# First whole-network kernel in raw Bass: group norm, deformable convolution, four-layer linear attention and expert-choice FFN, with hand-placed semaphores over five engines

A Trainium2 kernel in raw Bass, reviewed for correctness before it was run.

## The reference

~~~python
import numpy as np
import jax
import jax.numpy as jnp
def _softmax(x, axis=-1):
    return jax.nn.softmax(x, axis=axis)
def _gelu(x):
    return jax.nn.gelu(x, approximate=True)
def _silu(x):
    return jax.nn.silu(x)
def _sigmoid(x):
    return jax.nn.sigmoid(x)
def _layernorm(x, axis=-1, eps=1e-05):
    m = jnp.mean(x, axis=axis, keepdims=True)
    v = jnp.var(x, axis=axis, keepdims=True)
    return (x - m) / jnp.sqrt(v + eps)
def _scatter_add(tgt, idx, src, axis=0):
    return tgt.at[idx].add(src)
def _segment_sum(src, seg, n):
    return jax.ops.segment_sum(src, seg, n)
kernel_name = 'mk_conv_attn_hybrid_d2_conv_nchw128_r4_524494'
def setup_inputs(seed: int=0):
    np.random.seed(seed)
    _w = jnp.asarray
    def _rec_inputs():
        import jax
        import jax.numpy as jnp
        _gk = jax.random.key(seed)
        x = -0.0002928 + 1 * jax.random.normal(jax.random.fold_in(_gk, 1), (8, 32, 16, 16), jnp.float32)
        return x
    x = _rec_inputs()
    def _L0_conv_setup():
        import jax, jax.numpy as jnp
        from jax import lax
        import numpy as np
        K = 3
        STRIDE = 1
        PAD = 1
        DIL = 1
        def _deform_conv(x, w_off, b_off, w_dcn):
            B, C, H, W = x.shape
            Ho = (H + 2 * PAD - DIL * (K - 1) - 1) // STRIDE + 1
            Wo = (W + 2 * PAD - DIL * (K - 1) - 1) // STRIDE + 1
            KK = K * K
            offset = lax.conv_general_dilated(x, w_off, window_strides=(STRIDE, STRIDE), padding=[(PAD, PAD), (PAD, PAD)], rhs_dilation=(DIL, DIL), dimension_numbers=('NCHW', 'OIHW', 'NCHW'))
            offset = offset + b_off[None, :, None, None]
            off = offset.reshape(B, KK, 2, Ho, Wo)
            dy, dx = (off[:, :, 0], off[:, :, 1])
            ky, kx = jnp.meshgrid(jnp.arange(K), jnp.arange(K), indexing='ij')
            ky = (ky.reshape(-1) * DIL).astype(x.dtype)
            kx = (kx.reshape(-1) * DIL).astype(x.dtype)
            base_y = (jnp.arange(Ho) * STRIDE - PAD).astype(x.dtype)[None, :, None] + ky[:, None, None]
            base_x = (jnp.arange(Wo) * STRIDE - PAD).astype(x.dtype)[None, None, :] + kx[:, None, None]
            y = base_y[None] + dy
            xc = base_x[None] + dx
            y0 = jnp.floor(y)
            x0 = jnp.floor(xc)
            wy = y - y0
            wx = xc - x0
            y0i = y0.astype(jnp.int32)
            x0i = x0.astype(jnp.int32)
            def sample_one(xb, y0i, x0i, wy, wx):
                xf = xb.reshape(C, H * W)
                def corner(iy, ix):
                    valid = (iy >= 0) & (iy < H) & (ix >= 0) & (ix < W)
                    idx = jnp.clip(iy, 0, H - 1) * W + jnp.clip(ix, 0, W - 1)
                    v = jnp.take(xf, idx.reshape(-1), axis=1).reshape(C, KK, Ho, Wo)
                    return v * valid[None].astype(xb.dtype)
                v00 = corner(y0i, x0i)
                v01 = corner(y0i, x0i + 1)
                v10 = corner(y0i + 1, x0i)
                v11 = corner(y0i + 1, x0i + 1)
                return v00 * (1 - wy) * (1 - wx) + v01 * (1 - wy) * wx + v10 * wy * (1 - wx) + v11 * wy * wx
            sampled = jax.vmap(sample_one)(x, y0i, x0i, wy, wx)
            w = w_dcn.reshape(w_dcn.shape[0], C, KK)
            return jnp.einsum('bckhw,ock->bohw', sampled, w)
        key = jax.random.key(seed)
        k1, k2, k3, k4 = jax.random.split(key, 4)
        B, C, H, W, Co = (8, 32, 16, 16, 32)
        x = jax.random.normal(k1, (B, C, H, W), jnp.float32)
        w_off = jax.random.normal(k2, (2 * K * K, C, K, K), jnp.float32) * 0.01
        b_off = jax.random.normal(k3, (2 * K * K,), jnp.float32) * 0.01
        w_dcn = jax.random.normal(k4, (Co, C, K, K), jnp.float32) * (1.0 / np.sqrt(C * K * K))
        return {'x': x, 'w_off': w_off, 'b_off': b_off, 'w_dcn': w_dcn}
    _L0_conv_all = _L0_conv_setup()
    _L0_conv_in = {k: v for k, v in _L0_conv_all.items() if k in ('w_off', 'b_off', 'w_dcn')}
    del _L0_conv_all
    def _L1_attn_setup():
        import jax, jax.numpy as jnp
        import numpy as np
        B, N, D = (8, 512, 32)
        N_LAYER, N_HEAD = (4, 8)
        PARAMS_STD = 0.05
        def _attention(V, Q, Z):
            n = Z.shape[1]
            Attn = jnp.einsum('bni,ij,bmj->bnm', Z, Q, Z)
            values = jnp.einsum('ij,bnj->bni', V, Z)
            return jnp.einsum('bnm,bmi->bni', Attn, values) / n
        key = jax.random.key(seed)
        kz, kv, kq = jax.random.split(key, 3)
        Z = jax.random.normal(kz, (B, N, D), dtype=jnp.float32)
        v_matrix = PARAMS_STD * jax.random.normal(kv, (N_LAYER, N_HEAD, 1, D, D), dtype=jnp.float32)
        q_matrix = PARAMS_STD * jax.random.normal(kq, (N_LAYER, N_HEAD, 1, D, D), dtype=jnp.float32)
        return {'Z': Z, 'v_matrix': v_matrix, 'q_matrix': q_matrix}
    _L1_attn_all = _L1_attn_setup()
    _L1_attn_in = {k: v for k, v in _L1_attn_all.items() if k in ('v_matrix', 'q_matrix')}
    del _L1_attn_all
    def _L1_ffn_setup():
        import jax, jax.numpy as jnp
        import numpy as np
        B, S, D, E, H, O, K = (128, 512, 32, 16, 128, 32, 8)
        key = jax.random.key(seed)
        k0, k1, k2, k3 = jax.random.split(key, 4)
        x = jax.random.normal(k0, (B, S, D), dtype=jnp.float32)
        gate_w = jax.random.normal(k1, (E, D), dtype=jnp.float32) * (1.0 / np.sqrt(D))
        gate_b = jnp.zeros((E,), dtype=jnp.float32)
        weight1 = jax.random.uniform(k2, (E, D + 1, H), dtype=jnp.float32, minval=-1.0, maxval=1.0) * (1.0 / np.sqrt(D + 1))
        weight2 = jax.random.uniform(k3, (E, H + 1, O), dtype=jnp.float32, minval=-1.0, maxval=1.0) * (1.0 / np.sqrt(H + 1))
        return {'x': x, 'gate_w': gate_w, 'gate_b': gate_b, 'weight1': weight1, 'weight2': weight2}
    _L1_ffn_all = _L1_ffn_setup()
    _L1_ffn_in = {k: v for k, v in _L1_ffn_all.items() if k in ('gate_w', 'gate_b', 'weight1', 'weight2')}
    del _L1_ffn_all
    return {'x': x, 'L0_conv_w_off': _L0_conv_in['w_off'], 'L0_conv_b_off': _L0_conv_in['b_off'], 'L0_conv_w_dcn': _L0_conv_in['w_dcn'], 'L1_attn_v_matrix': _L1_attn_in['v_matrix'], 'L1_attn_q_matrix': _L1_attn_in['q_matrix'], 'L1_ffn_gate_w': _L1_ffn_in['gate_w'], 'L1_ffn_gate_b': _L1_ffn_in['gate_b'], 'L1_ffn_weight1': _L1_ffn_in['weight1'], 'L1_ffn_weight2': _L1_ffn_in['weight2']}
def reference(x, L0_conv_w_off, L0_conv_b_off, L0_conv_w_dcn, L1_attn_v_matrix, L1_attn_q_matrix, L1_ffn_gate_w, L1_ffn_gate_b, L1_ffn_weight1, L1_ffn_weight2):
    import jax
    import jax.numpy as jnp
    def _L0_conv_ref(x, w_off, b_off, w_dcn):
        import jax, jax.numpy as jnp
        from jax import lax
        import numpy as np
        K = 3
        STRIDE = 1
        PAD = 1
        DIL = 1
        def _deform_conv(x, w_off, b_off, w_dcn):
            B, C, H, W = x.shape
            Ho = (H + 2 * PAD - DIL * (K - 1) - 1) // STRIDE + 1
            Wo = (W + 2 * PAD - DIL * (K - 1) - 1) // STRIDE + 1
            KK = K * K
            offset = lax.conv_general_dilated(x, w_off, window_strides=(STRIDE, STRIDE), padding=[(PAD, PAD), (PAD, PAD)], rhs_dilation=(DIL, DIL), dimension_numbers=('NCHW', 'OIHW', 'NCHW'))
            offset = offset + b_off[None, :, None, None]
            off = offset.reshape(B, KK, 2, Ho, Wo)
            dy, dx = (off[:, :, 0], off[:, :, 1])
            ky, kx = jnp.meshgrid(jnp.arange(K), jnp.arange(K), indexing='ij')
            ky = (ky.reshape(-1) * DIL).astype(x.dtype)
            kx = (kx.reshape(-1) * DIL).astype(x.dtype)
            base_y = (jnp.arange(Ho) * STRIDE - PAD).astype(x.dtype)[None, :, None] + ky[:, None, None]
            base_x = (jnp.arange(Wo) * STRIDE - PAD).astype(x.dtype)[None, None, :] + kx[:, None, None]
            y = base_y[None] + dy
            xc = base_x[None] + dx
            y0 = jnp.floor(y)
            x0 = jnp.floor(xc)
            wy = y - y0
            wx = xc - x0
            y0i = y0.astype(jnp.int32)
            x0i = x0.astype(jnp.int32)
            def sample_one(xb, y0i, x0i, wy, wx):
                xf = xb.reshape(C, H * W)
                def corner(iy, ix):
                    valid = (iy >= 0) & (iy < H) & (ix >= 0) & (ix < W)
                    idx = jnp.clip(iy, 0, H - 1) * W + jnp.clip(ix, 0, W - 1)
                    v = jnp.take(xf, idx.reshape(-1), axis=1).reshape(C, KK, Ho, Wo)
                    return v * valid[None].astype(xb.dtype)
                v00 = corner(y0i, x0i)
                v01 = corner(y0i, x0i + 1)
                v10 = corner(y0i + 1, x0i)
                v11 = corner(y0i + 1, x0i + 1)
                return v00 * (1 - wy) * (1 - wx) + v01 * (1 - wy) * wx + v10 * wy * (1 - wx) + v11 * wy * wx
            sampled = jax.vmap(sample_one)(x, y0i, x0i, wy, wx)
            w = w_dcn.reshape(w_dcn.shape[0], C, KK)
            return jnp.einsum('bckhw,ock->bohw', sampled, w)
        return _deform_conv(x, w_off, b_off, w_dcn)
    def _L1_attn_ref(Z, v_matrix, q_matrix):
        import jax, jax.numpy as jnp
        import numpy as np
        B, N, D = (8, 512, 32)
        N_LAYER, N_HEAD = (4, 8)
        PARAMS_STD = 0.05
        def _attention(V, Q, Z):
            n = Z.shape[1]
            Attn = jnp.einsum('bni,ij,bmj->bnm', Z, Q, Z)
            values = jnp.einsum('ij,bnj->bni', V, Z)
            return jnp.einsum('bnm,bmi->bni', Attn, values) / n
        n_layer, n_head = (v_matrix.shape[0], v_matrix.shape[1])
        for i in range(n_layer):
            Zi = Z
            residues = jnp.zeros_like(Zi)
            for j in range(n_head):
                Vij = v_matrix[i, j, 0]
                Qij = q_matrix[i, j, 0]
                residues = residues + _attention(Vij, Qij, Zi)
            Z = Zi + residues / n_head
        return Z
    def _L1_ffn_ref(x, gate_w, gate_b, weight1, weight2):
        import jax, jax.numpy as jnp
        import numpy as np
        B, S, D, E, H, O, K = (128, 512, 32, 16, 128, 32, 8)
        Bn, Sn, Dn = x.shape
        logits = jnp.einsum('bsd,ed->bse', x, gate_w) + gate_b
        probs = jax.nn.softmax(logits, axis=1)
        vals, idx = jax.lax.top_k(probs.transpose(0, 2, 1), K)
        topv = vals.transpose(0, 2, 1)
        topi = idx.transpose(0, 2, 1)
        flat_idx = topi.reshape(Bn, K * E)
        gathered = jnp.take_along_axis(x, flat_idx[:, :, None], axis=1)
        gathered = gathered.reshape(Bn, K, E, Dn)
        pooled = jnp.einsum('bked,bke->bed', gathered, topv)
        ones = jnp.ones((E, Bn, 1), dtype=x.dtype)
        h = jnp.concatenate([pooled.transpose(1, 0, 2), ones], axis=-1)
        h = jax.nn.gelu(jnp.einsum('ebd,edh->ebh', h, weight1), approximate=False)
        h = jnp.concatenate([h, ones], axis=-1)
        out = jnp.einsum('ebh,eho->ebo', h, weight2)
        out = out.transpose(1, 0, 2)
        weighted = jnp.einsum('beo,bke->bkeo', out, topv).reshape(Bn, K * E, O)
        outputs = jnp.zeros((Bn, Sn, O), dtype=x.dtype)
        outputs = outputs.at[jnp.arange(Bn)[:, None], flat_idx].add(weighted)
        return outputs
    def _gn(v, G=32, eps=1e-05):
        B_, C_, H_, W_ = v.shape
        g = v.reshape(B_, G, C_ // G, H_, W_)
        m = jnp.mean(g, axis=(2, 3, 4), keepdims=True)
        s = jnp.var(g, axis=(2, 3, 4), keepdims=True)
        return ((g - m) / jnp.sqrt(s + eps)).reshape(v.shape)
    def _ln_c(v, eps=1e-06):
        m = jnp.mean(v, axis=1, keepdims=True)
        s = jnp.var(v, axis=1, keepdims=True)
        return (v - m) / jnp.sqrt(s + eps)
    def _ln_t(v, eps=1e-05):
        m = jnp.mean(v, axis=-1, keepdims=True)
        s = jnp.var(v, axis=-1, keepdims=True)
        return (v - m) / jnp.sqrt(s + eps)
    def _to_tokens(v):
        B_, C_, H_, W_ = v.shape
        return v.reshape(B_, C_, H_ * W_).transpose(0, 2, 1)
    def _from_tokens(t, like):
        B_, C_, H_, W_ = like.shape
        return t.transpose(0, 2, 1).reshape(B_, C_, H_, W_)
    x = x + _L0_conv_ref(_gn(x), L0_conv_w_off, L0_conv_b_off, L0_conv_w_dcn)
    t = _to_tokens(x)
    t = t + _L1_attn_ref(_ln_t(t), L1_attn_v_matrix, L1_attn_q_matrix)
    t = t + _L1_ffn_ref(_ln_t(t), L1_ffn_gate_w, L1_ffn_gate_b, L1_ffn_weight1, L1_ffn_weight2)
    x = _from_tokens(t, x)
    return x
_drawn_inputs = setup_inputs
def setup_inputs(seed=0):
    import zlib
    import numpy as np
    out = dict(_drawn_inputs(seed))
    spreads = {'L1_ffn_gate_b': (0.0, 0.8)}
    factors = {'L0_conv_b_off': 4.851, 'L1_ffn_gate_w': 8.0, 'L1_ffn_weight1': 8.0, 'L1_ffn_weight2': 8.0}
    for name, (base, spread) in spreads.items():
        noise = np.random.default_rng([zlib.crc32(name.encode()), seed]).standard_normal(out[name].shape)
        drawn = base * np.exp(spread * noise) if base else spread * noise
        out[name] = jnp.asarray(drawn.astype(out[name].dtype))
    for name, factor in factors.items():
        out[name] = (out[name] * factor).astype(out[name].dtype)
    return out
~~~

## The kernel

A first version; none has passed the check yet.

The kernel computes the whole block in one launch, with eight images held as two groups of four on 128 partitions. Bilinear sampling is written as products of hat functions, which PE transposes into sampling matrices and multiplies with the normalised image. Attention is reduced to a chain of 32x32 maps driven by the Gram matrix, so tokens are touched only at the start and the end. Expert routing uses top-8, match-replace and a mask, and gather and scatter become matmuls with the routing matrix.

~~~python
from contextlib import ExitStack
import numpy as np
import concourse.bass as bass
from concourse import mybir
F32 = mybir.dt.float32
ACT = mybir.ActivationFunctionType
ALU = mybir.AluOpType
AX = mybir.AxisListType
B, C, H, W = 8, 32, 16, 16
T = H * W
TAPS, KS = 9, 3
LAYERS, HEADS = 4, 8
E, HID, TOPK = 16, 128, 8
GN_EPS = LN_EPS = 1e-5
P = 128
GB = P // C
G = B // GB
PAIRS = GB // 2
BR = 4
BLOCKS = H // BR
BP = BR * W
UNITS = PAIRS * BLOCKS
WR = P // W
DENSE_ROWS = (0, WR)
LOCAL_ROWS = tuple(min(max(BR * j - 2, 0), H - WR) for j in range(BLOCKS))
NW = len(LOCAL_ROWS)
OC = 2 * TAPS
RING = 3
def constants():
    p = np.arange(P)
    img, ch = p // C, p % C
    t = {}
    t["identity"] = np.eye(P)
    t["same_image"] = (img[:, None] == img[None, :])
    sel = np.zeros((P, GB, OC))
    for b in range(GB):
        sel[b * OC + np.arange(OC), b, np.arange(OC)] = 1
    t["pick_offsets"] = sel
    row_in_block, col = (p % BP) // W, p % W
    k = np.arange(TAPS)
    x = col[:, None] + (k % KS - 1)[None]
    t["dx_base"] = x[:, :, None] - np.arange(W)
    y = row_in_block[:, None, None] + BR * np.arange(BLOCKS)[None, :, None] + (k // KS - 1)[None, None]
    t["dy_local"] = y[..., None] - (np.array(LOCAL_ROWS)[None, :, None, None] + np.arange(WR))
    t["dy_dense"] = y[..., None] - np.arange(H)
    t["layer_identity"] = (ch[:, None] == np.arange(C))
    t["image_expert"] = np.repeat(img[:, None] == np.arange(GB), E, axis=1)
    t["spread"] = (ch[:, None] == ch[None, :])
    t["quarter"] = (img[:, None] == np.arange(GB))
    t["own_expert"] = (p % E)[:, None] == np.arange(E)
    t["own_image"] = (p // E % GB)[:, None] == np.arange(GB)
    t["expert_columns"] = np.zeros((P, P))
    t["expert_columns"][:E] = np.arange(E)[:, None] == (p % E)[None]
    return {n: np.ascontiguousarray(a.reshape(P, -1).astype(np.float32)) for n, a in t.items()}
FIRST = ("identity", "pick_offsets")
def build(nc, ap, modes=("dense", "dense")):
    consts = constants()
    first_w = sum(consts[n].shape[1] for n in FIRST)
    all_w = sum(a.shape[1] for a in consts.values())
    with ExitStack() as ctx:
        def sb(name, shape):
            return ctx.enter_context(nc.sbuf_tensor(name, shape, F32))
        def sem(name):
            return ctx.enter_context(nc.semaphore(name))
        table = sb("table", [P, all_w])
        at = {}
        o = 0
        for n in list(FIRST) + [n for n in consts if n not in FIRST]:
            at[n] = table[:, o:o + consts[n].shape[1]]
            o += consts[n].shape[1]
        ident = at["identity"]
        same_image3 = at["same_image"].rearrange("p (b c) -> p b c", b=GB)
        x_in = [sb(f"x_in{g}", [P, T]) for g in range(G)]
        w_off = sb("w_off", [P, TAPS, GB * OC])
        b_off = sb("b_off", [P, 1])
        w_k47 = sb("w_k47", [P, 2, C])
        w_k8 = sb("w_k8", [P, P])
        q_t = sb("q_t", [P, LAYERS, HEADS * C])
        v_t = sb("v_t", [P, LAYERS, HEADS, C])
        gate_w = sb("gate_w", [P, GB * E])
        gate_b = sb("gate_b", [P, 1])
        w1 = sb("w1", [P, E // 4, HID])
        b1 = sb("b1", [E, HID])
        w2 = sb("w2", [P, E, C])
        b2 = sb("b2", [P, C])
        gn_stats = sb("gn_stats", [P, G, 6])
        gn_mv = sb("gn_mv", [P, G, 2])
        gn_r = sb("gn_r", [P, G, 5])
        gn_pad = [sb(f"gn_pad{g}", [P, H + 2, W + 2]) for g in range(G)]
        gn = [sb(f"gn{g}", [P, T]) for g in range(G)]
        gn_t = [sb(f"gn_t{g}", [P, NW, P]) for g in range(G)]
        off = [sb(f"off{g}", [GB * OC, T]) for g in range(G)]
        off_t = [sb(f"off_t{g}", [P, UNITS, TAPS, 2]) for g in range(G)]
        hat_y = sb("hat_y", [P, 2, BLOCKS * TAPS * H])
        hat_x = sb("hat_x", [P, 2, BLOCKS * TAPS * W])
        hats = sb("hats", [P, 2, TAPS * T])
        wts = sb("wts", [P, 2, BLOCKS * TAPS * 2 * P])
        samp = sb("samp", [P, 2, 2, T])
        samp8 = sb("samp8", [P, T])
        x1 = [sb(f"x1_{g}", [P, T]) for g in range(G)]
        ln_c = [sb(f"ln_c{g}", [P, T]) for g in range(G)]
        ln_sq = [sb(f"ln_sq{g}", [P, T]) for g in range(G)]
        ln_s = [sb(f"ln_s{g}", [P, 2, 7, 2 * GB]) for g in range(G)]
        z_t = [[sb(f"z_t{n}_{g}", [P, 2, P]) for g in range(G)] for n in range(2)]
        z = [[sb(f"z{n}_{g}", [P, T]) for g in range(G)] for n in range(2)]
        gram = [sb(f"gram{g}", [P, P]) for g in range(G)]
        qg = [sb(f"qg{g}", [P, HEADS * C]) for g in range(G)]
        step = [sb(f"step{g}", [P, C]) for g in range(G)]
        step_d = [sb(f"step_d{g}", [P, P]) for g in range(G)]
        ga_m = [sb(f"ga_m{g}", [P, 2, C]) for g in range(G)]
        map_d = [sb(f"map_d{g}", [P, P]) for g in range(G)]
        x2 = [sb(f"x2_{g}", [P, T]) for g in range(G)]
        logit = sb("logit", [P, T])
        logit_r = sb("logit_r", [P, T])
        top = sb("top", [P, TOPK])
        neg_max = sb("neg_max", [P, 1])
        prob = sb("prob", [P, T])
        prob_s = sb("prob_s", [P, 2])
        chosen = sb("chosen", [P, T])
        route = sb("route", [P, T])
        route_t = sb("route_t", [P, 2, P])
        pool_d = sb("pool_d", [P, G, GB * E])
        pool_e = sb("pool_e", [P, G * GB, E])
        hid = sb("hid", [P, P])
        ex_all = sb("ex_all", [P, E, C])
        ex = sb("ex", [P, C])
        ex_b = sb("ex_b", [P, C])
        ex_d = sb("ex_d", [P, GB, C])
        y = [sb(f"y{g}", [P, T]) for g in range(G)]
        bank = [ctx.enter_context(nc.psum_tensor(f"bank{i}", [P, 512], F32)) for i in range(8)]
        ring = bank[:RING]
        smp_ps = [bank[3], bank[4]]
        s8_ps = bank[5]
        conv_ps = bank[6]
        misc = bank[7]
        s = {n: sem(n) for n in (
            "x0_in", "x1_in", "tab0_in", "tab1_in", "woff_in", "wk_in", "qv_in", "ffn_in",
            "pad_set", "gn_var", "gn_std", "gn_done", "off_mm", "off_done", "gnt_mm", "gnt_done",
            "offt_mm", "offt_done", "dist", "absd", "hat", "prod", "evac", "smp_mm", "smp_done", "co_mm", "tr_bank",
            "s8_done", "conv_mm", "x1_done",
            "ln_tr", "ln_c", "ln_sq", "ln_var", "ln_std", "zt_done", "z_tr", "z_done",
            "gram_mm", "gram_done", "qg_mm", "qg_done", "st_mm", "st_done", "std_done",
            "ga_mm", "ga_done", "gm_mm", "gm_done", "map_mm", "map_done", "att_mm", "x2_done",
            "lg_mm", "lg_done", "top_done", "prob_done", "route_done", "rt_mm", "rt_done",
            "pl_mm", "pl_done", "sp_mm", "sp_done", "hid_mm", "hid_done", "ex_mm", "ex_done",
            "y_mm", "y_done", "out_done", "dve", "act")}
        block = ctx.enter_context(nc.Block())
        def windows(mode, j):
            return (j,) if mode == "local" else (0, NW - 1)
        def wcount(g):
            return len(windows(modes[g], 0))
        def bank0(g, pr):
            per = TAPS * BLOCKS // 4
            return sum(per * PAIRS * wcount(i) for i in range(g)) + per * wcount(g) * pr
        def banks_upto(g, pr, j):
            n = TAPS * wcount(g) * (j + 1)
            return bank0(g, pr) + -(-n // 4)
        def unit(u):
            return u // UNITS, u // BLOCKS % PAIRS, u % BLOCKS
        @block.sync
        def _(sp):
            sp.dma_start(x_in[0][:], ap["x"][0]).then_inc(s["x0_in"], 16)
            sp.dma_start(table[:, :first_w], ap["table"][:, :first_w]).then_inc(s["tab0_in"], 16)
            sp.dma_start(x_in[1][:], ap["x"][1]).then_inc(s["x1_in"], 16)
            sp.dma_start(table[:, first_w:], ap["table"][:, first_w:]).then_inc(s["tab1_in"], 16)
            sp.dma_start(w_k47[:], ap["w_k47"]).then_inc(s["wk_in"], 16)
            sp.dma_start(w_k8[:], ap["w_k8"]).then_inc(s["wk_in"], 16)
            sp.dma_start(q_t[:], ap["q_t"]).then_inc(s["qv_in"], 16)
            sp.dma_start(v_t[:], ap["v_t"]).then_inc(s["qv_in"], 16)
            sp.dma_start(gate_w[:], ap["gate_w"]).then_inc(s["ffn_in"], 16)
            sp.dma_start(gate_b[:], ap["gate_b"]).then_inc(s["ffn_in"], 16)
            sp.dma_start(w1[:], ap["w1"]).then_inc(s["ffn_in"], 16)
            sp.dma_start(b1[:], ap["b1"]).then_inc(s["ffn_in"], 16)
            sp.dma_start(w2[:], ap["w2"]).then_inc(s["ffn_in"], 16)
            sp.dma_start(b2[:], ap["b2"]).then_inc(s["ffn_in"], 16)
            for g in range(G):
                sp.wait_ge(s["y_done"], g + 1)
                sp.dma_start(ap["out"][g], y[g][:]).then_inc(s["out_done"], 16)
            sp.wait_ge(s["out_done"], 16 * G)
        FFN_IN = 16 * 6
        @block.gpsimd
        def _(pool):
            for g in range(G):
                pool.memset(gn_pad[g][:], 0.0).then_inc(s["pad_set"], 1)
        @block.vector
        def _(dve):
            count = [0]
            def link(ins):
                count[0] += 1
                ins.then_inc(s["dve"], 1)
                dve.wait_ge(s["dve"], count[0])
            def newton(r, v, tmp, final, signal):
                link(dve.scalar_tensor_tensor(out=tmp, in0=r, scalar=-0.5, in1=r, op0=ALU.mult, op1=ALU.mult))
                link(dve.tensor_tensor(tmp, tmp, v, ALU.mult))
                ins = dve.scalar_tensor_tensor(out=final, in0=tmp, scalar=1.5, in1=r, op0=ALU.add, op1=ALU.mult)
                link(ins) if signal is None else ins.then_inc(signal, 1)
            def group_norm(g):
                dve.wait_ge(s["x0_in"] if g == 0 else s["x1_in"], 16)
                link(dve.bn_stats(gn_stats[:, g, :], x_in[g][:]))
                link(dve.bn_aggr(gn_mv[:, g, :], gn_stats[:, g, :]))
                r = gn_r
                dve.tensor_scalar(r[:, g, 0:1], gn_mv[:, g, 1:2], GN_EPS, None, ALU.add).then_inc(s["gn_var"], 1)
                dve.wait_ge(s["gn_var"], g + 1)
                dve.wait_ge(s["gn_std"], g + 1)
                link(dve.reciprocal(r[:, g, 2:3], r[:, g, 1:2]))
                newton(r[:, g, 2:3], r[:, g, 0:1], r[:, g, 3:4], r[:, g, 4:5], None)
                dve.wait_ge(s["pad_set"], g + 1)
                dve.tensor_scalar(gn_pad[g][:, 1:H + 1, 1:W + 1], x_in[g][:].rearrange("p (h w) -> p h w", h=H),
                                  gn_mv[:, g, 0:1], r[:, g, 4:5], ALU.subtract, ALU.mult).then_inc(s["gn_done"], 1)
                dve.tensor_scalar(gn[g][:], x_in[g][:], gn_mv[:, g, 0:1], r[:, g, 4:5], ALU.subtract,
                                  ALU.mult).then_inc(s["gn_done"], 1)
            def offsets(g):
                dve.wait_ge(s["offt_mm"], g + 1)
                dve.tensor_copy(off_t[g][:].rearrange("p u k a -> p (u k a)"),
                                misc[:, 0:UNITS * OC]).then_inc(s["offt_done"], 1)
                dve.wait_ge(s["offt_done"], g + 1)
            def distances(g, pr):
                n, rows = g * PAIRS + pr, WR if modes[g] == "local" else H
                if n == 0:
                    dve.wait_ge(s["tab1_in"], 16)
                if n >= 2:
                    dve.wait_ge(s["prod"], BLOCKS * (n - 1))
                o = off_t[g][:, pr * BLOCKS:(pr + 1) * BLOCKS]
                ty = at["dy_local" if modes[g] == "local" else "dy_dense"]
                dve.tensor_tensor(
                    hat_y[:, n % 2, 0:BLOCKS * TAPS * rows].rearrange("p (u q) -> p u q", q=rows),
                    ty.rearrange("p (u q) -> p u q", q=rows),
                    o[:, :, :, 0].rearrange("p j k -> p (j k)").unsqueeze(2).broadcast_to([P, BLOCKS * TAPS, rows]),
                    ALU.add).then_inc(s["dist"], 1)
                dve.tensor_tensor(
                    hat_x[:, n % 2].rearrange("p (j k q) -> p j k q", j=BLOCKS, k=TAPS),
                    at["dx_base"].rearrange("p (k q) -> p k q", k=TAPS).unsqueeze(1)
                    .broadcast_to([P, BLOCKS, TAPS, W]),
                    o[:, :, :, 1].unsqueeze(3).broadcast_to([P, BLOCKS, TAPS, W]),
                    ALU.add).then_inc(s["dist"], 1)
            def product(g, pr, j):
                n, rows = g * PAIRS + pr, WR if modes[g] == "local" else H
                u = n * BLOCKS + j
                if j == 0:
                    dve.wait_ge(s["hat"], 2 * (n + 1))
                if u >= 2:
                    dve.wait_ge(s["tr_bank"], banks_upto(*unit(u - 2)))
                hy = hat_y[:, n % 2, j * TAPS * rows:(j + 1) * TAPS * rows].rearrange("p (k q) -> p k q", k=TAPS)
                hx = hat_x[:, n % 2, j * TAPS * W:(j + 1) * TAPS * W].rearrange("p (k q) -> p k q", k=TAPS)
                dve.tensor_tensor(
                    hats[:, u % 2, 0:TAPS * rows * W].rearrange("p (k r q) -> p k r q", k=TAPS, q=W),
                    hy.unsqueeze(3).broadcast_to([P, TAPS, rows, W]),
                    hx.unsqueeze(2).broadcast_to([P, TAPS, rows, W]), ALU.mult).then_inc(s["prod"], 1)
            def sampled(g, pr):
                n = g * PAIRS + pr
                dve.wait_ge(s["smp_mm"], n + 1)
                if n >= 1:
                    dve.wait_ge(s["conv_mm"], 2 * n)
                for i in range(2):
                    dve.tensor_copy(samp[:, i].rearrange("p k t -> p (k t)"), smp_ps[i][:]).then_inc(s["smp_done"], 1)
            def x1_sum(g):
                dve.wait_ge(s["co_mm"], g + 1)
                dve.tensor_tensor(x1[g][:], conv_ps[:, 0:T], x_in[g][:], ALU.add).then_inc(s["x1_done"], 1)
            def layer_norm(n, g):
                i = 2 * g + n
                st = ln_s[g][:, n]
                seg = lambda a: a.rearrange("p (s c) -> p s c", c=C)
                dve.wait_ge(s["ln_tr"], i + 1)
                link(dve.tensor_reduce(st[:, 0, :], seg(misc[:, 0:T]), AX.X, ALU.add))
                dve.scalar_tensor_tensor(out=seg(ln_c[g][:]), in0=st[:, 0, :].unsqueeze(2).broadcast_to([P, 2 * GB, C]),
                                         scalar=-1.0 / C, in1=seg(misc[:, 0:T]), op0=ALU.mult,
                                         op1=ALU.add).then_inc(s["ln_c"], 1)
                dve.wait_ge(s["ln_sq"], i + 1)
                link(dve.tensor_reduce(st[:, 1, :], seg(ln_sq[g][:]), AX.X, ALU.add))
                dve.tensor_scalar(st[:, 2, :], st[:, 1, :], 1.0 / C, LN_EPS, ALU.mult, ALU.add).then_inc(s["ln_var"], 1)
                dve.wait_ge(s["ln_var"], i + 1)
                dve.wait_ge(s["ln_std"], i + 1)
                link(dve.reciprocal(st[:, 4, :], st[:, 3, :]))
                newton(st[:, 4, :], st[:, 2, :], st[:, 5, :], st[:, 6, :], None)
                dve.wait_ge(s["ln_c"], i + 1)
                dve.tensor_tensor(seg(z_t[n][g][:].rearrange("p h q -> p (h q)")), seg(ln_c[g][:]),
                                  st[:, 6, :].unsqueeze(2).broadcast_to([P, 2 * GB, C]),
                                  ALU.mult).then_inc(s["zt_done"], 1)
            def spread_diag(out, compact, signal):
                dve.tensor_tensor(out.rearrange("p (b c) -> p b c", b=GB),
                                  compact.unsqueeze(1).broadcast_to([P, GB, C]), same_image3,
                                  ALU.mult).then_inc(signal, 1)
            def gram_start(g):
                dve.wait_ge(s["gram_mm"], g + 1)
                dve.tensor_tensor(gram[g][:], misc[:, 0:P], at["same_image"], ALU.mult).then_inc(s["gram_done"], 1)
                dve.wait_ge(s["gram_done"], (LAYERS * g) + 1)
            def chain_layer(g, l):
                n = g * LAYERS + l
                dve.wait_ge(s["st_mm"], n + 1)
                dve.scalar_tensor_tensor(out=step[g][:], in0=misc[:, 256:256 + C], scalar=1.0 / (T * HEADS),
                                         in1=at["layer_identity"], op0=ALU.mult, op1=ALU.add).then_inc(s["st_done"], 1)
                dve.wait_ge(s["st_done"], n + 1)
                if l < LAYERS - 1:
                    spread_diag(step_d[g][:], step[g][:], s["std_done"])
                    dve.wait_ge(s["ga_mm"], g * (LAYERS - 1) + l + 1)
                    dve.tensor_copy(ga_m[g][:, 0], misc[:, 288:288 + C]).then_inc(s["ga_done"], 1)
                    dve.wait_ge(s["gm_mm"], g * (LAYERS - 1) + l + 1)
                    if l < LAYERS - 2:
                        link(dve.tensor_copy(ga_m[g][:, 1], misc[:, 320 + C:320 + 2 * C]))
                    else:
                        spread_diag(map_d[g][:], misc[:, 320 + C:320 + 2 * C], s["gm_done"])
                    spread_diag(gram[g][:], misc[:, 320:320 + C], s["gram_done"])
                else:
                    dve.wait_ge(s["map_mm"], g + 1)
                    spread_diag(map_d[g][:], misc[:, 288:288 + C], s["map_done"])
            def x2_sum(g):
                dve.wait_ge(s["att_mm"], g + 1)
                dve.tensor_tensor(x2[g][:], misc[:, 0:T], x1[g][:], ALU.add).then_inc(s["x2_done"], 1)
            def experts():
                dve.wait_ge(s["lg_done"], 1)
                dve.max(top[:], logit[:]).then_inc(s["top_done"], 1)
                dve.wait_ge(s["top_done"], 1)
                dve.tensor_scalar(neg_max[:], top[:, 0:1], -1.0, None, ALU.mult).then_inc(s["top_done"], 1)
                link(dve.match_replace(logit_r[:], top[:], logit[:], -3.0e38))
                link(dve.tensor_tensor(chosen[:], logit[:], logit_r[:], ALU.not_equal))
                dve.wait_ge(s["prob_done"], 1)
                link(dve.reciprocal(prob_s[:, 1:2], prob_s[:, 0:1]))
                dve.scalar_tensor_tensor(out=route[:], in0=prob[:], scalar=prob_s[:, 1:2], in1=chosen[:],
                                         op0=ALU.mult, op1=ALU.mult).then_inc(s["route_done"], 1)
                dve.wait_ge(s["rt_mm"], 1)
                dve.tensor_copy(route_t[:].rearrange("p h q -> p (h q)"), misc[:, 0:2 * P]).then_inc(s["rt_done"], 1)
                dve.wait_ge(s["pl_mm"], 1)
                dve.tensor_tensor(pool_d[:], bank[0][:, 0:P].rearrange("p (g q) -> p g q", g=G),
                                  at["image_expert"].unsqueeze(1).broadcast_to([P, G, GB * E]),
                                  ALU.mult).then_inc(s["pl_done"], 1)
                dve.wait_ge(s["sp_mm"], 1)
                dve.tensor_tensor(pool_e[:].rearrange("p i (j r) -> p (i j) r", r=4),
                                  bank[1][:, 0:P].rearrange("p (n r) -> p n r", r=4),
                                  at["quarter"].unsqueeze(1).broadcast_to([P, P // 4, 4]),
                                  ALU.mult).then_inc(s["sp_done"], 1)
                dve.wait_ge(s["ex_mm"], 1)
                link(dve.tensor_tensor(ex_all[:], bank[3][:].rearrange("p (e o) -> p e o", e=E),
                                       at["own_expert"].unsqueeze(2).broadcast_to([P, E, C]), ALU.mult))
                link(dve.tensor_reduce(ex[:], ex_all[:].rearrange("p e o -> p o e"), AX.X, ALU.add))
                link(dve.tensor_tensor(ex_b[:], ex[:], b2[:], ALU.add))
                dve.tensor_tensor(ex_d[:], ex_b[:].unsqueeze(1).broadcast_to([P, GB, C]),
                                  at["own_image"].unsqueeze(2).broadcast_to([P, GB, C]),
                                  ALU.mult).then_inc(s["ex_done"], 1)
                for g in range(G):
                    dve.wait_ge(s["y_mm"], g + 1)
                    dve.tensor_tensor(y[g][:], bank[4 + g][:, 0:T], x2[g][:], ALU.add).then_inc(s["y_done"], 1)
            for g in range(G):
                group_norm(g)
            for g in range(G):
                offsets(g)
                distances(g, 0)
                for pr in range(PAIRS):
                    if pr + 1 < PAIRS:
                        distances(g, pr + 1)
                    for j in range(BLOCKS):
                        product(g, pr, j)
                    sampled(g, pr)
                x1_sum(g)
            for g in range(G):
                layer_norm(0, g)
                gram_start(g)
                for l in range(LAYERS):
                    chain_layer(g, l)
                x2_sum(g)
                layer_norm(1, g)
            dve.wait_ge(s["ffn_in"], FFN_IN)
            experts()
        @block.scalar
        def _(act):
            act.dma_start(w_off[:], ap["w_off"]).then_inc(s["woff_in"], 16)
            act.dma_start(b_off[:], ap["b_off"]).then_inc(s["woff_in"], 16)
            def group_norm(g):
                act.wait_ge(s["gn_var"], g + 1)
                act.activation(gn_r[:, g, 1:2], gn_r[:, g, 0:1], ACT.Sqrt).then_inc(s["gn_std"], 1)
            def offsets(g):
                act.wait_ge(s["off_mm"], g + 1)
                if g == 0:
                    act.wait_ge(s["woff_in"], 32)
                act.activation(off[g][:], misc[0:GB * OC, 0:T], ACT.Identity,
                               bias=b_off[0:GB * OC, 0:1]).then_inc(s["off_done"], 1)
                act.wait_ge(s["gnt_mm"], g + 1)
                act.copy(gn_t[g][:].rearrange("p w q -> p (w q)"), conv_ps[:]).then_inc(s["gnt_done"], 1)
            def hat(g, pr):
                n, rows = g * PAIRS + pr, WR if modes[g] == "local" else H
                for a, (buf, size) in enumerate(((hat_y, BLOCKS * TAPS * rows), (hat_x, BLOCKS * TAPS * W))):
                    d = buf[:, n % 2, 0:size]
                    act.wait_ge(s["dist"], 2 * n + a + 1)
                    act.activation(d, d, ACT.Abs).then_inc(s["absd"], 1)
                    act.wait_ge(s["absd"], 2 * n + a + 1)
                    act.activation(d, d, ACT.Relu, bias=1.0, scale=-1.0).then_inc(s["hat"], 1)
            def evacuate(g, pr, i0, i1):
                n = g * PAIRS + pr
                for i in range(i0, i1):
                    f = bank0(g, pr) + i
                    act.wait_ge(s["tr_bank"], f + 1)
                    act.copy(wts[:, n % 2, 512 * i:512 * i + 512], ring[f % RING][:]).then_inc(s["evac"], 1)
            def s8(g):
                act.wait_ge(s["smp_mm"], (g + 1) * PAIRS)
                if g >= 1:
                    act.wait_ge(s["co_mm"], g)
                act.copy(samp8[:], s8_ps[:, 0:T]).then_inc(s["s8_done"], 1)
            def layer_norm(n, g):
                i = 2 * g + n
                act.wait_ge(s["ln_c"], i + 1)
                act.activation(ln_sq[g][:], ln_c[g][:], ACT.Square).then_inc(s["ln_sq"], 1)
                act.wait_ge(s["ln_var"], i + 1)
                act.activation(ln_s[g][:, n, 3, :], ln_s[g][:, n, 2, :], ACT.Sqrt).then_inc(s["ln_std"], 1)
                act.wait_ge(s["z_tr"], i + 1)
                act.copy(z[n][g][:], bank[5][:, 0:T]).then_inc(s["z_done"], 1)
            for g in range(G):
                group_norm(g)
            for g in range(G):
                offsets(g)
                per = TAPS * BLOCKS * wcount(g) // 4
                hat(g, 0)
                for pr in range(PAIRS):
                    if pr + 1 < PAIRS:
                        hat(g, pr + 1)
                    n = g * PAIRS + pr
                    if n >= 2:
                        act.wait_ge(s["smp_mm"], n - 1)
                    evacuate(g, pr, 0, per)
                s8(g)
            for g in range(G):
                layer_norm(0, g)
                for l in range(LAYERS):
                    n = g * LAYERS + l
                    act.wait_ge(s["qg_mm"], n + 1)
                    act.copy(qg[g][:], misc[:, 0:HEADS * C]).then_inc(s["qg_done"], 1)
                layer_norm(1, g)
            act.wait_ge(s["ffn_in"], FFN_IN)
            act.wait_ge(s["lg_mm"], 1)
            act.activation(logit[:], misc[:, 0:T], ACT.Identity, bias=gate_b[:, 0:1]).then_inc(s["lg_done"], 1)
            act.wait_ge(s["lg_done"], 1)
            act.wait_ge(s["top_done"], 2)
            act.activation(prob[:], logit[:], ACT.Exp, bias=neg_max[:, 0:1],
                           accum_out=prob_s[:, 0:1]).then_inc(s["prob_done"], 1)
            act.wait_ge(s["hid_mm"], 1)
            act.activation(hid[:], bank[2][:, 0:P], ACT.Gelu).then_inc(s["hid_done"], 1)
        @block.tensor
        def _(pe):
            def offsets(g):
                pe.wait_ge(s["gn_done"], 2 * g + 1)
                if g == 0:
                    pe.wait_ge(s["woff_in"], 32)
                    pe.wait_ge(s["tab0_in"], 16)
                else:
                    pe.wait_ge(s["offt_done"], g)
                for t in range(TAPS):
                    dy, dx = divmod(t, KS)
                    mm = pe.matmul(misc[0:GB * OC, 0:T], w_off[:, t, :], gn_pad[g][:, dy:dy + H, dx:dx + W],
                                   start=(t == 0), stop=(t == TAPS - 1))
                mm.then_inc(s["off_mm"], 1)
                if g:
                    pe.wait_ge(s["x1_done"], g)
                pe.wait_ge(s["gn_done"], 2 * g + 2)
                for w, r in enumerate(LOCAL_ROWS):
                    mm = pe.transpose(conv_ps[:, w * P:(w + 1) * P], gn[g][:, r * W:(r + WR) * W], ident)
                mm.then_inc(s["gnt_mm"], 1)
                pe.wait_ge(s["off_done"], g + 1)
                for pr in range(PAIRS):
                    for j in range(BLOCKS):
                        u = pr * BLOCKS + j
                        for i in range(2):
                            mm = pe.matmul(misc[i * BP:(i + 1) * BP, u * OC:(u + 1) * OC],
                                           off[g][:, j * BP:(j + 1) * BP],
                                           at["pick_offsets"][0:GB * OC, (2 * pr + i) * OC:(2 * pr + i + 1) * OC],
                                           start=True, stop=True)
                mm.then_inc(s["offt_mm"], 1)
            def transposes(g, pr, j):
                nw = wcount(g)
                u = (g * PAIRS + pr) * BLOCKS + j
                pe.wait_ge(s["prod"], u + 1)
                for i in range(TAPS * nw):
                    slot = j * TAPS * nw + i
                    f = bank0(g, pr) + slot // 4
                    if slot % 4 == 0 and f >= RING:
                        pe.wait_ge(s["evac"], f - RING + 1)
                    t, h = divmod(i, nw)
                    mm = pe.transpose(ring[f % RING][:, (slot % 4) * P:(slot % 4 + 1) * P],
                                      hats[:, u % 2, (t * nw + h) * P:(t * nw + h + 1) * P], ident)
                    if slot % 4 == 3:
                        mm.then_inc(s["tr_bank"], 1)
            def sample(g, pr, j):
                nw = wcount(g)
                n = g * PAIRS + pr
                if j == 0:
                    if n == 0:
                        pass
                    else:
                        pe.wait_ge(s["smp_done"], 2 * n)
                    if pr == 0:
                        pe.wait_ge(s["gnt_done"], g + 1)
                        if g:
                            pe.wait_ge(s["s8_done"], g)
                pe.wait_ge(s["evac"], banks_upto(g, pr, j))
                w = wts[:, n % 2, 0:BLOCKS * TAPS * nw * P].rearrange(
                    "q (j k h i p) -> q j k h i p", j=BLOCKS, k=TAPS, h=nw, i=2)
                mm = None
                for i in range(2):
                    b = 2 * pr + i
                    for h, win in enumerate(windows(modes[g], j)):
                        lhs = gn_t[g][:, win, b * C:(b + 1) * C]
                        for jj in range(4):
                            mm = pe.matmul(
                                smp_ps[i][jj * C:(jj + 1) * C, :].rearrange("p (k t) -> p k t", k=2)[:, :, j * BP:(j + 1) * BP],
                                lhs, w[:, j, jj:TAPS - 1:4, h, i, :], start=(h == 0), stop=(h == nw - 1),
                                tile_position=(0, jj * C))
                        mm = pe.matmul(s8_ps[b * C:(b + 1) * C, j * BP:(j + 1) * BP], lhs, w[:, j, TAPS - 1, h, i, :],
                                       start=(h == 0), stop=(h == nw - 1), tile_position=(0, b * C))
                if j == BLOCKS - 1:
                    mm.then_inc(s["smp_mm"], 1)
            def contract(g, pr):
                n = g * PAIRS + pr
                if n == 0:
                    pe.wait_ge(s["wk_in"], 32)
                if pr == 0:
                    pe.wait_ge(s["gnt_done"], g + 1)
                pe.wait_ge(s["smp_done"], 2 * (n + 1))
                for i in range(2):
                    b = 2 * pr + i
                    for k in range(2):
                        mm = pe.matmul(conv_ps[b * C:(b + 1) * C, 0:T], w_k47[:, k, :], samp[:, i, k, :],
                                       start=(k == 0), stop=False, tile_position=(0, b * C), skip_group_check=True)
                    mm.then_inc(s["conv_mm"], 1)
            def contract8(g):
                pe.wait_ge(s["s8_done"], g + 1)
                pe.matmul(conv_ps[:, 0:T], w_k8[:], samp8[:], start=False, stop=True,
                          skip_group_check=True).then_inc(s["co_mm"], 1)
            def layer_norm(n, g, src, done):
                i = 2 * g + n
                pe.wait_ge(s[done], g + 1)
                for h in range(2):
                    mm = pe.transpose(misc[:, h * P:(h + 1) * P], src[g][:, h * P:(h + 1) * P], ident)
                mm.then_inc(s["ln_tr"], 1)
            def z_back(n, g):
                i = 2 * g + n
                pe.wait_ge(s["zt_done"], i + 1)
                if i >= 1:
                    pe.wait_ge(s["z_done"], i)
                for h in range(2):
                    mm = pe.transpose(bank[5][:, h * P:(h + 1) * P], z_t[n][g][:, h, :], ident)
                mm.then_inc(s["z_tr"], 1)
            def gram_start(g):
                pe.wait_ge(s["zt_done"], 2 * g + 1)
                for h in range(2):
                    mm = pe.matmul(misc[:, 0:P], z_t[0][g][:, h, :], z_t[0][g][:, h, :], start=(h == 0), stop=(h == 1))
                mm.then_inc(s["gram_mm"], 1)
            def chain_layer(g, l):
                n = g * LAYERS + l
                pe.wait_ge(s["gram_done"], n + 1)
                if n == 0:
                    pe.wait_ge(s["qv_in"], 32)
                pe.matmul(misc[:, 0:HEADS * C], gram[g][:], q_t[:, l, :], start=True, stop=True).then_inc(s["qg_mm"], 1)
                pe.wait_ge(s["qg_done"], n + 1)
                for h in range(HEADS):
                    for b in range(GB):
                        r = slice(b * C, (b + 1) * C)
                        mm = pe.matmul(misc[r, 256:256 + C], qg[g][r, h * C:(h + 1) * C], v_t[r, l, h, :],
                                       start=(h == 0), stop=(h == HEADS - 1), tile_position=(b * C, b * C),
                                       skip_group_check=True)
                mm.then_inc(s["st_mm"], 1)
                pe.wait_ge(s["st_done"], n + 1)
                if l < LAYERS - 1:
                    m = g * (LAYERS - 1) + l
                    pe.matmul(misc[:, 288:288 + C], gram[g][:], step[g][:], start=True, stop=True).then_inc(s["ga_mm"], 1)
                    pe.wait_ge(s["std_done"], m + 1)
                    pe.wait_ge(s["ga_done"], m + 1)
                    pe.matmul(misc[:, 320:320 + C], step_d[g][:], ga_m[g][:, 0], start=True, stop=True)
                    mt = at["layer_identity"] if l == 0 else ga_m[g][:, 1]
                    pe.matmul(misc[:, 320 + C:320 + 2 * C], step_d[g][:], mt, start=True,
                              stop=True).then_inc(s["gm_mm"], 1)
                else:
                    pe.wait_ge(s["gm_done"], g + 1)
                    pe.matmul(misc[:, 288:288 + C], map_d[g][:], step[g][:], start=True, stop=True).then_inc(s["map_mm"], 1)
            def attend(g):
                pe.wait_ge(s["map_done"], g + 1)
                pe.wait_ge(s["z_done"], 2 * g + 1)
                pe.matmul(misc[:, 0:T], map_d[g][:], z[0][g][:], start=True, stop=True).then_inc(s["att_mm"], 1)
            def experts():
                pe.wait_ge(s["ffn_in"], FFN_IN)
                pe.wait_ge(s["z_done"], 2 * G)
                for g in range(G):
                    mm = pe.matmul(misc[g * GB * E:(g + 1) * GB * E, 0:T], gate_w[:], z[1][g][:], start=True, stop=True)
                mm.then_inc(s["lg_mm"], 1)
                pe.wait_ge(s["route_done"], 1)
                for h in range(2):
                    mm = pe.transpose(misc[:, h * P:(h + 1) * P], route[:, h * P:(h + 1) * P], ident)
                mm.then_inc(s["rt_mm"], 1)
                pe.wait_ge(s["rt_done"], 1)
                for g in range(G):
                    for h in range(2):
                        mm = pe.matmul(bank[0][:, g * GB * E:(g + 1) * GB * E], z_t[1][g][:, h, :],
                                       route_t[:, h, g * GB * E:(g + 1) * GB * E], start=(h == 0), stop=(h == 1))
                mm.then_inc(s["pl_mm"], 1)
                pe.wait_ge(s["pl_done"], 1)
                pe.matmul(bank[1][:, 0:P], at["spread"], pool_d[:].rearrange("p g q -> p (g q)"), start=True,
                          stop=True).then_inc(s["sp_mm"], 1)
                pe.matmul(bank[2][:, 0:P], b1[:], at["expert_columns"][0:E, :], start=True, stop=False,
                          skip_group_check=True)
                pe.wait_ge(s["sp_done"], 1)
                for j in range(E // 4):
                    mm = pe.matmul(bank[2][:, 0:P].rearrange("p (i e) -> p i e", e=E)[:, :, 4 * j:4 * j + 4],
                                   w1[:, j, :], pool_e[:, :, 4 * j:4 * j + 4], start=False, stop=(j == E // 4 - 1),
                                   skip_group_check=True)
                mm.then_inc(s["hid_mm"], 1)
                pe.wait_ge(s["hid_done"], 1)
                pe.matmul(bank[3][:], hid[:], w2[:].rearrange("p e o -> p (e o)"), start=True,
                          stop=True).then_inc(s["ex_mm"], 1)
                pe.wait_ge(s["ex_done"], 1)
                for g in range(G):
                    r = slice(g * GB * E, (g + 1) * GB * E)
                    pe.matmul(bank[4 + g][:, 0:T], ex_d[r].rearrange("p b o -> p (b o)"), route[r, :], start=True,
                              stop=True).then_inc(s["y_mm"], 1)
            for g in range(G):
                offsets(g)
                for pr in range(PAIRS):
                    for j in range(BLOCKS):
                        transposes(g, pr, j)
                        if j:
                            sample(g, pr, j - 1)
                    sample(g, pr, BLOCKS - 1)
                    contract(g, pr)
                contract8(g)
            for g in range(G):
                layer_norm(0, g, x1, "x1_done")
                gram_start(g)
                z_back(0, g)
                for l in range(LAYERS):
                    chain_layer(g, l)
                attend(g)
                layer_norm(1, g, x2, "x2_done")
                z_back(1, g)
            experts()
def kernel(x, L0_conv_w_off, L0_conv_b_off, L0_conv_w_dcn, L1_attn_v_matrix, L1_attn_q_matrix,
           L1_ffn_gate_w, L1_ffn_gate_b, L1_ffn_weight1, L1_ffn_weight2):
    import concourse.bacc as bacc
    from concourse.bass_utils import run_bass_kernel_spmd
    f = np.float32
    consts = constants()
    names = list(FIRST) + [n for n in consts if n not in FIRST]
    a = {"table": np.concatenate([consts[n] for n in names], axis=1)}
    a["x"] = np.asarray(x).reshape(G, P, T)
    wo = np.asarray(L0_conv_w_off).reshape(OC, C, TAPS).transpose(1, 2, 0)
    w = np.zeros((GB, C, TAPS, GB, OC), f)
    for b in range(GB):
        w[b, :, :, b] = wo
    a["w_off"] = w.reshape(P, TAPS, GB * OC)
    a["b_off"] = np.zeros((P, 1), f)
    a["b_off"][:GB * OC, 0] = np.tile(np.asarray(L0_conv_b_off), GB)
    wd = np.asarray(L0_conv_w_dcn).reshape(C, C, TAPS).transpose(2, 1, 0)
    a["w_k47"] = np.ascontiguousarray(wd[:8].reshape(2, P, C).transpose(1, 0, 2))
    w8 = np.zeros((GB, C, GB, C), f)
    for b in range(GB):
        w8[b, :, b] = wd[8]
    a["w_k8"] = w8.reshape(P, P)
    q = np.asarray(L1_attn_q_matrix)[:, :, 0].transpose(3, 0, 1, 2).reshape(C, LAYERS, HEADS * C)
    a["q_t"] = np.tile(q, (GB, 1, 1))
    v = np.asarray(L1_attn_v_matrix)[:, :, 0].transpose(3, 0, 1, 2)
    a["v_t"] = np.tile(v, (GB, 1, 1, 1))
    gw = np.zeros((GB, C, GB, E), f)
    for b in range(GB):
        gw[b, :, b] = np.asarray(L1_ffn_gate_w).T
    a["gate_w"] = gw.reshape(P, GB * E)
    a["gate_b"] = np.tile(np.asarray(L1_ffn_gate_b), B).reshape(P, 1)
    w1, w2 = np.asarray(L1_ffn_weight1), np.asarray(L1_ffn_weight2)
    a["w1"] = np.ascontiguousarray(w1[:, :C].reshape(E // 4, P, HID).transpose(1, 0, 2))
    a["b1"] = np.ascontiguousarray(w1[:, C])
    a["w2"] = np.ascontiguousarray(w2[:, :HID].transpose(1, 0, 2))
    a["b2"] = np.tile(w2[:, HID], (B, 1))
    nc = bacc.Bacc("TRN2", target_bir_lowering=False, num_devices=1)
    ap = {n: nc.dram_tensor("in_" + n, v.shape, F32, kind="ExternalInput").ap() for n, v in a.items()}
    ap["out"] = nc.dram_tensor("out", (G, P, T), F32, kind="ExternalOutput").ap()
    build(nc, ap)
    r = run_bass_kernel_spmd(nc, [{"in_" + n: v for n, v in a.items()}], core_ids=[0])
    return r.results[0]["out"].reshape(B, C, H, W)
~~~

## The check

The check is the build for the chip, then a run in the instruction-level simulator with its race detector on. The run must end, and the outputs must be finite and agree with the reference within bounds. The ways it can end:

A. it passes
B. a data race: two accesses to the same memory (SBUF, PSUM or DRAM) that nothing orders, a PSUM bank conflict among them
C. a semaphore race: a wait that different increments can meet, or an increment or clear that is not ordered with a wait and can change what the wait sees
D. deadlock or hang: instructions wait on each other for ever, whether the build finds the cycle, the simulator stops, or the run times out
E. NaN or inf turns up in an output or on the way
F. wrong values: finite, but they differ from the reference by more than the check allows
G. a read of memory that was never written or still holds another tile's data, or an access out of bounds
H. the build refuses the kernel: no space, an operand or instruction that the hardware rules do not allow, or a check of the builder such as low-precision accumulation
I. the chip stops the program with an error

## The review, before the run

**Transpose ring, the densest protocol.** Dense mode gives 18 slots per unit and 72 per pair, so 18 banks per pair and `bank0` = 0, 18, 36, 54.
- PE waits `evac >= f - RING + 1` before bank f. ACT waits `tr_bank >= f + 1`. PE and ACT therefore never share a ring bank.
- Unit j=0 ends half way through bank 4. `banks_upto` rounds up to 5, and slots 18 and 19 of the next unit complete that bank.
- `sample(j-1)` is issued after `transposes(j)`, so its wait can be met. The product for u waits only on work needing product u-1, so there is no cycle.
- `hats` reuse is covered by that wait. `wts` reuse is covered by `smp_mm >= n-1`, and `hat_y`/`hat_x` reuse by `prod >= BLOCKS*(n-1)`.

**Sampling banks.**
- `smp_ps` is rewritten after `smp_done >= 2n`, `samp` after `conv_mm >= 2n`, and `s8_ps` after `s8_done >= g`. `samp8` is rewritten after `co_mm >= g`.
- `conv_ps` passes from the transposes to the ACT copy (`gnt_done`), to `contract`, to `x1_sum`. The next group waits `x1_done >= g`.
- `contract` sets the written bits of each quadrant over columns 0:256, so `contract8` with `start=False` adds as intended.

**`misc` bank.**
- Each writer follows the last reader: `off_done`, `offt_done`, `zt_done`, `gram_done`, `qg_done`, `st_done`, `ga_done`, `map_done`, `x2_done`, `route_done`.
- PE starts `layer_norm(0, 0, ...)` on `x1_done >= 1`, while DVE may still read `conv_ps` for g=1. That is another bank, and the earlier `prod` waits order PE after the second `offt` copy.
- `gram_done` rises four times per group, matching `n + 1` with n = 4g+l. `std_done`, `ga_mm` and `gm_mm` rise three times, matching `m`.

**Same-engine dependencies.** The Trainium skill's VectorE page says the drain does not make a read-after-write safe without a semaphore. DVE reads of its own results pass through `link` or an explicit wait; the `ln_c`, `ln_var`, `st_done` and `top_done` paths all have one. ACT waits on `absd` between Abs and Relu, and on `lg_done` before Exp.

**Loads.** Shared DMA semaphores are awaited only at their full totals (32, 32, 32, 96). PE never waits on `tab1_in`, but DVE does before `dist`, and PE follows through `prod`.

**Mathematics.**
- The hats equal bilinear weights with zero outside the image, and windows 0 and 3 start at rows 0 and 8.
- The tap split jj+4k matches `w_k47`.
- The chain gives M = I + ΣQGVᵀ/(256·8), G' = MᵀGM, and the running transpose (M0M1M2)ᵀ used as `lhsT`. Attention therefore ends as Z·M0M1M2M3, and `x2` adds `x1`.
- The `w1` quarter mask, `b1` through `expert_columns`, `own_expert`, and `ex_d` against `route` all index (image, expert) consistently. Softmax runs over tokens, as in the reference.

**Space and initialisation.** About 175 KiB per partition, eight PSUM banks and 73 semaphores fit. The `gn_pad` border is zeroed before the interior is written. All 144 columns of `off_t` and all 576 of each hat buffer are written.

**Numerics.** Everything is fp32, with a Newton step after square root and reciprocal. Top-8 flips need logit gaps near rounding size, and the flipped weights are small.

**Least trust: `sample`.** It opens groups in four quadrants of one bank at once (`start=(h == 0)` inside the `jj` loop) without `skip_group_check`, while the similar loop in `chain_layer` sets it. The skill's PSUM page makes zero regions bank × quadrant, so the values are right; only a coarser group check would object. Smaller doubts are a 2-D output against a 3-D moving operand in the offset convolution, and the diagonal row tiles in `chain_layer`, which share a bank but not a quadrant.

Chances: A 0.69, B 0.06, C 0.01, D 0.02, E 0.02, F 0.06, G 0.02, H 0.11, I 0.01.

Forecast: A

## The result

The version passed the check.

## Why

The pass shows that the build accepted the kernel, the run ended, the race detector stayed quiet and the values were within bounds. The explanation below comes from reading the code; no earlier try and no run with a part left out is shown.

**Transpose ring.** In dense mode a unit has 9 × 2 = 18 transposes and a bank holds four, so unit j=0 of the first pair ends half way through bank 4.
- `return bank0(g, pr) + -(-n // 4)` rounds up, so `sample` for that unit waits for `evac` 5. Slots 18 and 19, which fill bank 4, belong to `transposes` for j=1.
- PE can meet this wait only because `sample(g, pr, j - 1)` stands after `transposes(g, pr, j)`. With `sample(g, pr, j)` there instead, and for j=0 too, PE would wait for `evac` 5 with only four banks signalled, and would hang.
- Rounding down would let `product` for unit 2, waiting for `tr_bank` 4 instead of 5, overwrite `hats` while PE still needed slots 16 and 17. For `sample` of unit j=0 the rounding is not decisive here, because the ring waits inside `transposes` for j=1 already reach `evac` 6 (bank 8).
- `pe.wait_ge(s["evac"], f - RING + 1)` keeps PE off a ring bank that ACT is still copying. ACT's `act.wait_ge(s["tr_bank"], f + 1)` is the other half.

**Accumulation in shared banks.** In `sample`, each quadrant of `smp_ps[i]` has one open group at a time: `h == 0` starts it and `h == 1` ends it before the next `j`. A later start clears the bits of finished columns and leaves their data.
- `contract` leaves sums of eight taps in `conv_ps`, and `contract8` adds the ninth with `start=False`. A `start=True` there would have replaced the eight-tap sum.

**The `misc` bank.** It carries logits, Gram matrices, chain products and transposes in turn, with a handshake at each change of hands.
- In `chain_layer`, PE issues the next `qg` matmul only after `pe.wait_ge(s["gram_done"], n + 1)`, and DVE raises `gram_done` on its last read of the bank in each layer but the last of a group.
- `gram_done` rises 1 + 3 times per group, which matches n = 4g + l. Without the increment in `gram_start`, PE would wait at the first layer for ever.
- PE's first `layer_norm` waits only for `x1_done` 1. The `offt` copy of group 1 is ordered before it because PE has already waited for group 1's `prod`, and DVE raises that after `dve.wait_ge(s["offt_done"], g + 1)`.

**DVE reading its own results.** Short chains go through `link` or a wait on the signal just raised.
- Two reads have no direct wait on the producer's signal and are ordered by way of PE. `x2_sum` reads `x1` after `att_mm`, and PE had waited for `x1_done`. The final sum reads `x2` after `y_mm`, and PE had waited for `x2_done`.

**Values.** The chain computes Q G Vᵀ, the reference's attention with Z factored out, scaled by `1.0 / (T * HEADS)`. Taps split as jj and jj + 4, which is how `w_k47` is laid out.

**Not settled.** The margin to the bounds is not shown. Only `modes=("dense", "dense")` was built; the `local` branches were not run, and `dy_local` was loaded but not read. Nothing shows whether every `skip_group_check` is needed, or how close the eighth and ninth routing logits come.

## On a chip

The Trainium skill's page on ScalarE activation LUTs gives the table generator's error budgets as 65536 ULP for `Sqrt` and 400 for `Exp`; the code repairs the square root with `newton`, but uses `Exp` and `Gelu` as they come. Nothing shown says whether the simulator carries that error, so accuracy on a chip is open. Run time on a chip is not shown either.

## The review in hindsight

The forecast was right. Its most concrete step was putting numbers to the ring: 18 slots per unit, a half-filled bank 4, `banks_upto` giving 5, and then the remark that "`sample(j-1)` is issued after `transposes(j)`, so its wait can be met". That one ordering separates a working pipeline from a hang.

The review named `sample` as least trusted because a coarser group check might refuse four open groups in one bank. The check accepted it, and the argument by bank and quadrant already in the review was enough for the values.

Two steps were thinner than they sounded. "DVE reads of its own results pass through `link` or an explicit wait" does not trace `x1` in `x2_sum` and `x2` in the final sum, where the explicit wait is on PE, which had itself waited for `x1_done` or `x2_done`. The conclusion holds, but that path needed tracing.

"The flipped weights are small" was stated without a number, although `L1_ffn_gate_w` is scaled by 8. The pass shows that no harmful flip occurred on the checked inputs; it does not prove the general claim.

## What to carry to other kernels

When work units do not fill whole buffers, compute the first rounded count by hand. Then check that the instructions filling the shared buffer stand, in the waiting engine's own order, before the wait.

When one PSUM bank serves many stages, list its writers and readers in order and find the semaphore at each change of hands, including those that hold only by way of a third engine. When groups share a bank, check that no `start` falls between another group's start and its last matmul in the same quadrant.
